# A change to a kernel

A Trainium2 kernel in Tile. Each change is traced through the code before it is run; then its result is given, and at the end why.

## The inputs

From the reference program:

~~~python
kernel_name = 'mk_xattn_ffn_d1_seqx_r2_6088c4'
~~~

The reference program's inputs, by name, type and shape:

~~~text
x: float32 [2, 2048, 512]
ctx_1024: float32 [2, 128, 512]
mask_Bx1xSxS2_fk0: float32 [2, 1, 2048, 128]
L0_xattn_wq_w: float32 [512, 512]
L0_xattn_wq_b: float32 [512]
L0_xattn_wk_w: float32 [512, 512]
L0_xattn_wk_b: float32 [512]
L0_xattn_wv_w: float32 [512, 512]
L0_xattn_wv_b: float32 [512]
L0_xattn_wo_w: float32 [512, 512]
L0_xattn_wo_b: float32 [512]
L0_ffn_w_freq_real: float32 [512, 512]
L0_ffn_w_freq_imag: float32 [512, 512]
L0_ffn_bias: float32 [512]
~~~

## The kernel

This version passes the check below.

~~~python
import math
from contextlib import ExitStack
import concourse.bass as bass
import concourse.tile as tile
from concourse import mybir
from concourse.masks import make_identity
from concourse._compat import with_exitstack
FP = mybir.dt.float32
AF = mybir.ActivationFunctionType
ALU = mybir.AluOpType
AX = mybir.AxisListType
P = 128
LN_EPS = 1e-5
MASKED = -1e9
UNIT = -MASKED
@with_exitstack
def kernel_body(
    ctx: ExitStack,
    tc: tile.TileContext,
    x: bass.AP,
    enc: bass.AP,
    mask: bass.AP,
    wq_w: bass.AP,
    wq_b: bass.AP,
    wk_w: bass.AP,
    wk_b: bass.AP,
    wv_w: bass.AP,
    wv_b: bass.AP,
    wo_w: bass.AP,
    wo_b: bass.AP,
    wf_re: bass.AP,
    wf_im: bass.AP,
    ffn_b: bass.AP,
    dft_cos: bass.AP,
    dft_sin: bass.AP,
    out: bass.AP,
):
    nc = tc.nc
    B, S, D = x.shape
    K = enc.shape[1]
    DH = 32
    H = D // DH
    NC = D // P
    NR = P // DH
    HH = H // 2
    TG = 4
    GQ = TG * P
    assert K == P and S % GQ == 0 and NC == 4 and NR == 4
    SCALE = 1.0 / math.sqrt(DH)
    const = ctx.enter_context(tc.tile_pool(name="const", bufs=1))
    big = ctx.enter_context(tc.tile_pool(name="big", bufs=1))
    work = ctx.enter_context(tc.tile_pool(name="work", bufs=2))
    small = ctx.enter_context(tc.tile_pool(name="small", bufs=4))
    ps_sc = ctx.enter_context(
        tc.tile_pool(name="ps_sc", bufs=2, space=bass.MemoryType.PSUM)
    )
    ps_tp = ctx.enter_context(
        tc.tile_pool(name="ps_tp", bufs=2, space=bass.MemoryType.PSUM)
    )
    ps_mm = ctx.enter_context(
        tc.tile_pool(name="ps_mm", bufs=2, space=bass.MemoryType.PSUM)
    )
    HD = D // 2
    HC = NC // 2
    def big_tile(tag, bufs, name):
        return big.tile([P, NC, D], FP, tag=tag, bufs=bufs, name=name)
    def chunks(rows):
        return rows.rearrange("(c p) n -> p c n", p=P)
    def const_tile(shape, name):
        return const.tile(shape, FP, tag=name, name=name)
    ident = const_tile([P, P], "ident")
    make_identity(nc, ident)
    ctx.enter_context(tc.manual_schedule())
    flip = const_tile([P, P], "flip")
    nc.vector.tensor_copy(flip, ident[:, P - 1 :: -1])
    power = const_tile([P, TG], "power")
    nc.vector.memset(power, -0.5)
    ngroups = B * S // GQ
    last = ngroups - 1
    def place(i):
        return divmod(i * GQ, S)
    rows, groups, masks = {}, {}, {}
    def load_rows(i):
        b, q0 = place(i)
        rows[i] = []
        for t in range(TG):
            xt = work.tile([P, D], FP, tag="rows", bufs=TG, name=f"rows_{i}_{t}")
            nc.sync.dma_start(xt, x[b, q0 + t * P : q0 + (t + 1) * P, :])
            rows[i].append(xt)
    def load_residual(i):
        b, q0 = place(i)
        xs = groups[i] = big_tile("x", 2, f"x_{i}")
        for t in range(TG):
            nc.sync.dma_start(xs[:, t, :], x[b, q0 + t * P : q0 + (t + 1) * P, :])
    def load_mask(i):
        b, q0 = place(i)
        mt = masks[i] = work.tile([P, TG, K], FP, tag="mask", name=f"mask_{i}")
        nc.sync.dma_start(
            mt, mask[b, 0, q0 : q0 + GQ, :].rearrange("(t p) k -> p t k", p=P)
        )
    bk = const_tile([P, NC], "bk")
    nc.scalar.dma_start(bk, wk_b.rearrange("(c p) -> p c", p=P))
    bq = const_tile([P, NC], "bq")
    nc.scalar.dma_start(bq, wq_b.rearrange("(c p) -> p c", p=P))
    wk = big_tile("qT", 2, "wk")
    wv = big_tile("qT", 2, "wv")
    wq = const_tile([P, NC, D], "wq")
    enc_sb = []
    for b in range(B):
        e = work.tile([P, D], FP, tag="norm", bufs=3, name=f"enc_{b}")
        nc.sync.dma_start(e, enc[b])
        enc_sb.append(e)
    nc.scalar.dma_start(wk, chunks(wk_w))
    load_rows(0)
    nc.scalar.dma_start(wq, chunks(wq_w))
    load_mask(0)
    nc.sync.dma_start(wv, chunks(wv_w))
    bv = const_tile([P, D], "bv")
    nc.sync.dma_start(bv, wv_b.partition_broadcast(P))
    wr = big_tile("x", 2, "wr")
    wi = big_tile("x", 2, "wi")
    row0 = work.tile([1, 2, D], FP, tag="w", bufs=5, name="row0")
    load_rows(1)
    nc.sync.dma_start(wr[:, :HC, :], chunks(wf_re[1 : HD + 1, :]))
    nc.sync.dma_start(wr[:, HC:, :], chunks(wf_re[HD:, :]))
    nc.sync.dma_start(row0[:, 0, :], wf_re[0:1, :])
    nc.sync.dma_start(row0[:, 1, :], wf_im[0:1, :])
    nc.sync.dma_start(wi[:, :HC, :], chunks(wf_im[1 : HD + 1, :]))
    nc.sync.dma_start(wi[:, HC:, :], chunks(wf_im[HD:, :]))
    dft = big_tile("pt", 6, "dft")
    nc.sync.dma_start(dft[:, :HC, :], chunks(dft_cos[HD:, :]))
    nc.sync.dma_start(dft[:, HC:, :], chunks(dft_sin[HD:, :]))
    wo = const_tile([P, NC, D], "wo")
    nc.sync.dma_start(wo, chunks(wo_w))
    bo = const_tile([P, D], "bo")
    nc.sync.dma_start(bo, wo_b.partition_broadcast(P))
    bf = const_tile([P, D], "bf")
    nc.sync.dma_start(bf, ffn_b.partition_broadcast(P))
    def transpose_rows(dst, src, name, eng):
        ps = ps_tp.tile([P, NC, P], FP, tag="tp", name=f"tp_{name}")
        for c in range(NC):
            nc.tensor.transpose(ps[:, c, :], src[:, c * P : (c + 1) * P], ident)
        if eng is nc.scalar:
            nc.scalar.copy(dst, ps)
        else:
            eng.tensor_copy(dst, ps)
    def chain(name, lhs, rhs, width=D):
        ps = ps_mm.tile([P, D], FP, tag="mm", name=name)
        for c in range(NC):
            nc.tensor.matmul(
                ps[:, :width], lhs(c), rhs(c), start=(c == 0), stop=(c == NC - 1)
            )
        return ps[:, :width]
    def statistics(xt, mv, name):
        st = small.tile([P, 6], FP, tag="st", name=f"st_{name}")
        nc.vector.bn_stats(st, xt)
        nc.vector.bn_aggr(mv, st)
    def inverse_deviations(rstd, var):
        nc.gpsimd.tensor_scalar(rstd, var, LN_EPS, None, ALU.add)
        nc.gpsimd.tensor_tensor(rstd, rstd, power[:, : rstd.shape[1]], ALU.pow)
    def normalize(dst, src, mv, rstd):
        nc.vector.tensor_scalar(
            dst, src, mv[:, 0:1], rstd, ALU.subtract, ALU.mult
        )
    rels, stats, xnTs, qTs = {}, {}, {}, {}
    def relative(i):
        rels[i] = []
        for t in range(TG):
            d = work.tile([P, D], FP, tag="rel", bufs=4, name=f"rel_{i}_{t}")
            xt = rows[i][t]
            nc.gpsimd.tensor_scalar(d, xt, xt[:, 0:1], None, ALU.subtract)
            rels[i].append(d)
    def query_statistics(i, first, end):
        if first == 0:
            mv = small.tile([P, TG, 2], FP, tag="mv", name=f"mv_{i}")
            rstd = small.tile([P, TG], FP, tag="rstd", name=f"rstd_{i}")
            stats[i] = mv, rstd
        mv, rstd = stats[i]
        for t in range(first, end):
            statistics(rels[i][t], mv[:, t, :], f"a{i}_{t}")
        if end == TG:
            inverse_deviations(rstd, mv[:, :, 1])
    def query_norm(i, t):
        mv, rstd = stats[i]
        normalize(rels[i][t], rels[i][t], mv[:, t, :], rstd[:, t : t + 1])
    def query_transposes(i, t):
        if t == 0:
            xnTs[i] = big_tile("xnT", 1, f"xnT_{i}")
        transpose_rows(
            xnTs[i][:, :, t * P : (t + 1) * P], rels[i][t], f"a{i}_{t}", nc.scalar
        )
    class Queries:
        def __init__(self, i, g):
            self.i, self.g = i, g
        def pe(self):
            i, g = self.i, self.g
            if g == 0:
                qTs[i] = big_tile("qT", 2, f"qT_{i}")
            self.ps = chain(
                f"q_{i}_{g}",
                lambda c: wq[:, c, g * P : (g + 1) * P],
                lambda c: xnTs[i][:, c, :],
            )
        def evict(self):
            nc.scalar.activation(
                qTs[self.i][:, self.g, :],
                self.ps,
                AF.Identity,
                bias=bq[:, self.g : self.g + 1],
            )
        on_vector = False
    weights = {}
    def scores(i, t):
        b = place(i)[0]
        sc = [
            ps_sc.tile([P, 2, NC, K], FP, tag="sc", name=f"sc_{i}_{t}_{hf}")
            for hf in range(2)
        ]
        for g in range(NC):
            for r in range(NR):
                rows = slice(r * DH, (r + 1) * DH)
                nc.tensor.matmul(
                    sc[r // 2][:, r % 2, g, :],
                    qTs[i][rows, g, t * P : (t + 1) * P],
                    kT[rows, g, b * K : (b + 1) * K],
                    start=True,
                    stop=True,
                )
        return sc
    class Softmax:
        def __init__(self, i, t, hf, sc):
            self.n = f"{i}_{t}_{hf}"
            self.sc = sc
            self.mrow = masks[i][:, t, :].unsqueeze(1).to_broadcast([P, HH, K])
        def masked(self):
            self.w = work.tile([P, HH, K], FP, tag="w", bufs=5, name=f"w_{self.n}")
            nc.vector.tensor_tensor(
                self.w, self.sc.rearrange("p r g k -> p (r g) k"), self.mrow, ALU.mult
            )
        def maxima(self):
            w = self.w
            nc.vector.scalar_tensor_tensor(w, w, 0.0, w, ALU.is_equal, ALU.subtract)
            self.nmax = small.tile([P, HH], FP, tag="nmax", name=f"nmax_{self.n}")
            nc.vector.tensor_reduce(self.nmax, w, AX.X, ALU.min)
            nc.vector.tensor_scalar(self.nmax, self.nmax, UNIT, None, ALU.mult)
        def exponentials(self):
            w = self.w
            self.den = small.tile([P, HH], FP, tag="den", name=f"den_{self.n}")
            for h in range(HH):
                nc.scalar.activation(
                    w[:, h, :],
                    w[:, h, :],
                    AF.Exp,
                    bias=self.nmax[:, h : h + 1],
                    scale=-UNIT,
                    accum_out=self.den[:, h : h + 1],
                )
        def divided(self):
            w = self.w
            rden = small.tile([P, HH], FP, tag="rden", name=f"rden_{self.n}")
            nc.vector.reciprocal(rden, self.den)
            nc.gpsimd.tensor_tensor(
                w, w, rden.unsqueeze(2).to_broadcast([P, HH, K]), ALU.mult
            )
    pts = {}
    def transposed_weights(i, t, first, end):
        if t == 0 and first == 0:
            pts[i] = [big_tile("pt", 6, f"pt_{i}_{g}") for g in range(NC)]
        ws = weights[i, t]
        for g in range(first, end):
            ps = ps_tp.tile([P, NR, P], FP, tag="tp", name=f"tpw_{i}_{t}_{g}")
            for r in range(NR):
                nc.tensor.transpose(
                    ps[:, r, :], ws[r // 2].w[:, (r % 2) * NC + g, :], ident
                )
            nc.scalar.copy(pts[i][g][:, :, t * P : (t + 1) * P], ps)
    cTs = {}
    def context(i, first, end):
        b = place(i)[0]
        if first == 0:
            cTs[i] = big_tile("cT", 1, f"cT_{i}")
        cT = cTs[i]
        for g in range(first, end):
            ps = ps_mm.tile([P, GQ], FP, tag="mm", name=f"c_{i}_{g}")
            for r in range(NR):
                h = g * NR + r
                nc.tensor.matmul(
                    ps[r * DH : (r + 1) * DH, :],
                    v[:, b, h * DH : (h + 1) * DH],
                    pts[i][g][:, r, :],
                    start=True,
                    stop=True,
                )
            nc.scalar.copy(cT[:, g, :], ps)
    def output_bias(i):
        xs = groups[i]
        for t in range(TG):
            nc.gpsimd.tensor_tensor(xs[:, t, :], xs[:, t, :], bo, ALU.add)
    fstats = {}
    class Project:
        def __init__(self, i, t):
            self.i, self.t = i, t
        def pe(self):
            i, t = self.i, self.t
            self.ps = chain(
                f"o_{i}_{t}",
                lambda c: cTs[i][:, c, t * P : (t + 1) * P],
                lambda c: wo[:, c, :],
            )
        def evict(self):
            xt = groups[self.i][:, self.t, :]
            nc.vector.tensor_tensor(xt, self.ps, xt, ALU.add)
        on_vector = True
    def ffn_statistics(i, t):
        n = f"f{i}_{t}"
        mv = small.tile([P, 2], FP, tag="mvf", name=f"mv_{n}")
        rstd = small.tile([P, 1], FP, tag="rstdf", name=f"rstd_{n}")
        statistics(groups[i][:, t, :], mv, n)
        inverse_deviations(rstd, mv[:, 1:2])
        fstats[i, t] = mv, rstd
    norms, nTs = {}, {}
    def ffn_norm(i, t):
        xt = groups[i][:, t, :]
        mv, rstd = fstats.pop((i, t))
        n = work.tile([P, D], FP, tag="norm", bufs=3, name=f"norm_f{i}_{t}")
        normalize(n, xt, mv, rstd)
        nc.gpsimd.tensor_tensor(xt, xt, bf, ALU.add)
        norms[i, t] = n
    def ffn_transposes(i, t):
        nTs[i, t] = work.tile([P, NC, P], FP, tag="nT", name=f"nT_{i}_{t}")
        transpose_rows(nTs[i, t], norms.pop((i, t)), f"f{i}_{t}", nc.scalar)
    class Ffn:
        def __init__(self, i, t):
            self.i, self.t = i, t
        def pe(self):
            nT = nTs.pop((self.i, self.t))
            self.ps = chain(
                f"y_{self.i}_{self.t}",
                lambda c: nT[:, c, :],
                lambda c: m_ffn[:, c, :],
            )
        def evict(self):
            b, q0 = place(self.i)
            xt = groups[self.i][:, self.t, :]
            nc.vector.tensor_tensor(xt, self.ps, xt, ALU.add)
            nc.sync.dma_start(
                out[b, q0 + self.t * P : q0 + (self.t + 1) * P, :], xt
            )
        on_vector = True
    encT = work.tile([P, NC, B * K], FP, tag="w", bufs=5, name="encT")
    kT = const_tile([P, NC, B * K], "kT")
    v = const_tile([P, B, D], "v")
    def keys():
        for b in range(B):
            transpose_rows(
                encT[:, :, b * K : (b + 1) * K], enc_sb[b], f"enc_{b}", nc.scalar
            )
        for g in range(NC):
            ps = chain(
                f"k_{g}",
                lambda c: wk[:, c, g * P : (g + 1) * P],
                lambda c: encT[:, c, :],
                B * K,
            )
            nc.vector.tensor_scalar(
                kT[:, g, :], ps, bk[:, g : g + 1], SCALE / UNIT, ALU.add, ALU.mult
            )
    class Values:
        def __init__(self, b):
            self.b = b
        def pe(self):
            self.ps = chain(
                f"v_{self.b}",
                lambda c: encT[:, c, self.b * K : (self.b + 1) * K],
                lambda c: wv[:, c, :],
            )
        def evict(self):
            nc.vector.tensor_tensor(v[:, self.b, :], self.ps, bv, ALU.add)
        on_vector = True
    m_ffn = const_tile([P, NC, D], "m_ffn")
    half = big_tile("pt", 6, "half")
    cols = big.tile([P, 4, HC, HD], FP, tag="cT", bufs=1, name="cols")
    class FoldRows:
        def __init__(self, name, t, other, sign, c):
            self.name, self.t, self.other, self.sign = name, t, other, sign
            self.c = c
        def pe(self):
            t, c = self.t, self.c
            self.low = ps_mm.tile([P, D], FP, tag="mm", name=f"low_{self.name}_{c}")
            nc.tensor.matmul(
                self.low, flip, t[:, HC - 1 - c, :], start=True, stop=True
            )
        def evict(self):
            t, c = self.t, self.c
            total, high = t[:, HC - 1 - c, :], t[:, HC + c, :]
            nc.vector.tensor_tensor(total, self.low, high, ALU.add)
            if c == 0:
                nc.vector.tensor_copy(total[0:1, :], high[0:1, :])
            nc.vector.tensor_tensor(high, high, self.low, ALU.subtract)
            if c == 0:
                nc.vector.tensor_scalar(
                    high[0:1, :], row0[:, self.other, :], self.sign, None, ALU.mult
                )
        on_vector = True
    def fold_columns():
        nc.vector.memset(dft[0:1, HC, :], 1.0)
        up, down = slice(HD + 1, D), slice(HD - 1, 0, -1)
        rp, rm, ip, im = wr[:, :HC, :], wr[:, HC:, :], wi[:, :HC, :], wi[:, HC:, :]
        for k, (x1, x2, op, first) in enumerate(
            (
                (rp[:, :, up], rp[:, :, down], ALU.add, rp[:, :, HD : HD + 1]),
                (im[:, :, up], im[:, :, down], ALU.add, im[:, :, HD : HD + 1]),
                (ip[:, :, down], ip[:, :, up], ALU.subtract, rp[:, :, 0:1]),
                (rm[:, :, up], rm[:, :, down], ALU.subtract, im[:, :, 0:1]),
            )
        ):
            nc.vector.tensor_tensor(cols[:, k, :, 1:], x1, x2, op)
            nc.vector.tensor_copy(cols[:, k, :, 0:1], first)
    class Half:
        def __init__(self, what, g):
            self.what, self.g = what, g
        def pe(self):
            what, g = self.what, self.g
            self.ps = chain(
                f"half_{what}_{g}",
                lambda i: cols[
                    :,
                    2 * what + i // HC,
                    HC - 1 - i if i < HC else i - HC,
                    g * P : (g + 1) * P,
                ],
                lambda i: dft[:, i, :],
            )
        def evict(self):
            nc.scalar.copy(half[:, self.what * HC + self.g, :], self.ps)
        on_vector = False
    class FfnMatrix:
        def __init__(self, g):
            self.g = g
        def pe(self):
            g = self.g
            self.ps = chain(
                f"m_{g}",
                lambda i: half[:, i, g * P : (g + 1) * P],
                lambda i: dft[:, i, :],
            )
        def evict(self):
            nc.scalar.mul(m_ffn[:, self.g, :], self.ps, 1.0 / D)
        on_vector = False
    carried = []
    def run(job):
        job.pe()
        job.evict()
    def call(work):
        for f, *args in work:
            f(*args)
    def slot(i, t, chains, turned=None, early=(), pool=(), on_a=(), on_b=(), on_c=(), end=()):
        first, second, third = chains
        sc = scores(i, t)
        halves = weights[i, t] = [Softmax(i, t, hf, sc[hf]) for hf in range(2)]
        halves[0].masked()
        while carried:
            carried.pop(0).evict()
        call(pool)
        call(early)
        halves[0].maxima()
        def start(job):
            if job:
                job.pe()
                if not job.on_vector:
                    job.evict()
        def finish(job):
            if job and job.on_vector:
                job.evict()
        start(first)
        if turned:
            transposed_weights(*turned, 0, NC // 2)
        halves[0].exponentials()
        halves[1].masked()
        finish(first)
        call(on_a)
        halves[1].maxima()
        start(second)
        if turned:
            transposed_weights(*turned, NC // 2, NC)
        halves[1].exponentials()
        halves[0].divided()
        finish(second)
        call(on_b)
        if third:
            third.pe()
            if end:
                third.evict()
            else:
                carried.append(third)
        call(end)
        halves[1].divided()
        call(on_c)
    relative(0)
    query_statistics(0, 0, TG)
    keys()
    for t in range(TG):
        query_norm(0, t)
        query_transposes(0, t)
    for g in range(NC):
        run(Queries(0, g))
    relative(1)
    query_statistics(1, 0, TG)
    for t in range(TG):
        query_norm(1, t)
    folds = [
        FoldRows(name, w, other, sign, c)
        for name, w, other, sign in (("wr", wr, 1, -1.0), ("wi", wi, 0, 1.0))
        for c in range(HC)
    ]
    halves_of = [Half(what, g) for what in range(2) for g in range(HC)]
    m = [FfnMatrix(g) for g in range(NC)]
    none = [None] * TG
    for i in range(ngroups):
        p, pp, n, nn = i - 1, i - 2, i + 1, i + 2
        has_n, has_nn = n <= last, nn <= last
        q = [Queries(n, g) for g in range(NC)] if has_n else none
        q_nn = Queries(nn, 0) if has_nn else None
        o = [Project(p, t) for t in range(TG)] if p >= 0 else none
        f_pp = [Ffn(pp, t) for t in range(TG)] if pp >= 0 else none
        f_p = Ffn(p, 0) if p >= 0 else None
        if i == 0:
            first, second = [Values(0), Values(1), q[0]], [q[1], q[2], q[3]]
            third, fourth = halves_of[:3], [halves_of[3], m[0], q_nn]
        else:
            if i == 1:
                first, second = [m[1], m[2], q[1]], [q[2], q[3], m[3]]
            else:
                first, second = [f_pp[1], f_pp[2], q[1]], [q[2], q[3], f_pp[3]]
            third, fourth = o[:3], [o[3], f_p, q_nn]
        def ahead(*work):
            return list(work) if has_nn else []
        def behind(*work):
            return list(work) if p >= 0 else []
        def before(*work):
            return list(work) if pp >= 0 else []
        call(ahead((load_rows, nn)))
        if has_n:
            load_mask(n)
        call(before((load_residual, p)))
        slot(
            i,
            0,
            first,
            turned=(p, TG - 1) if p >= 0 else None,
            early=(
                [(query_transposes, n, t) for t in range(TG)]
                if i == 0
                else before((ffn_transposes, pp, 1), (ffn_transposes, pp, 2))
            ),
            pool=ahead((relative, nn)),
            on_b=before((ffn_norm, pp, 3)) + ahead((query_statistics, nn, 0, 2)),
            end=behind((context, p, 0, 2)),
        )
        slot(
            i,
            1,
            second,
            turned=(i, 0),
            early=behind((context, p, 2, NC)) + before((ffn_transposes, pp, 3)),
            pool=behind((output_bias, p)) if p > 0 else [],
            on_b=ahead((query_statistics, nn, 2, TG)),
            on_c=ahead((query_norm, nn, 0), (query_norm, nn, 1)),
            end=[(run, job) for job in folds] + [(fold_columns,)] if i == 0 else [],
        )
        if i == 0:
            load_residual(0)
        slot(
            i,
            2,
            third,
            turned=(i, 1),
            early=ahead((query_transposes, nn, 0), (query_transposes, nn, 1)),
            pool=behind((output_bias, p)) if p == 0 else [],
            on_b=behind((ffn_statistics, p, 0))
            + ahead((query_norm, nn, 2), (query_norm, nn, 3)),
            on_c=behind((ffn_statistics, p, 1), (ffn_norm, p, 0)),
        )
        slot(
            i,
            3,
            fourth,
            turned=(i, 2),
            early=ahead((query_transposes, nn, 2), (query_transposes, nn, 3))
            + behind((ffn_transposes, p, 0)),
            on_a=behind((ffn_statistics, p, 2)),
            on_b=behind((ffn_statistics, p, 3), (ffn_norm, p, 1)),
            on_c=behind((ffn_norm, p, 2)),
        )
    while carried:
        carried.pop(0).evict()
    p = last - 1
    load_residual(last)
    f = [Ffn(p, t) for t in range(TG)]
    ffn_transposes(p, 1)
    ffn_transposes(p, 2)
    run(f[1])
    ffn_norm(p, 3)
    run(f[2])
    ffn_transposes(p, 3)
    output_bias(last)
    run(f[3])
    transposed_weights(last, TG - 1, 0, NC)
    context(last, 0, NC)
    o = [Project(last, t) for t in range(TG)]
    f = [Ffn(last, t) for t in range(TG)]
    for t in range(2):
        run(o[t])
        ffn_statistics(last, t)
        ffn_norm(last, t)
    for t in range(TG):
        ffn_transposes(last, t)
        if t + 2 < TG:
            run(o[t + 2])
            ffn_statistics(last, t + 2)
            ffn_norm(last, t + 2)
        run(f[t])
_INS = [
    "x",
    "ctx_1024",
    "mask_Bx1xSxS2_fk0",
    "L0_xattn_wq_w",
    "L0_xattn_wq_b",
    "L0_xattn_wk_w",
    "L0_xattn_wk_b",
    "L0_xattn_wv_w",
    "L0_xattn_wv_b",
    "L0_xattn_wo_w",
    "L0_xattn_wo_b",
    "L0_ffn_w_freq_real",
    "L0_ffn_w_freq_imag",
    "L0_ffn_bias",
]
def kernel(**inputs):
    import numpy as np
    import concourse.bacc as bacc
    from concourse.bass_utils import run_bass_kernel_spmd
    arrays = {f"in_{n}_dram": np.ascontiguousarray(inputs[n]) for n in _INS}
    d = arrays["in_x_dram"].shape[-1]
    turn = np.arange(d)
    angle = 2.0 * np.pi * (np.outer(turn, turn) % d) / d
    arrays["dft_cos_dram"] = np.cos(angle).astype(np.float32)
    arrays["dft_sin_dram"] = np.sin(angle).astype(np.float32)
    nc = bacc.Bacc("TRN2", target_bir_lowering=False, num_devices=1)
    args = [
        nc.dram_tensor(n, a.shape, mybir.dt.from_np(a.dtype), kind="ExternalInput").ap()
        for n, a in arrays.items()
    ]
    shape = arrays["in_x_dram"].shape
    args.append(nc.dram_tensor("out_0_dram", shape, FP, kind="ExternalOutput").ap())
    with tile.TileContext(nc) as tc:
        kernel_body(tc, *args)
    r = run_bass_kernel_spmd(nc, [arrays], core_ids=[0])
    return r.results[0]["out_0_dram"]
~~~

## The check

Each version is built for the chip and then run in the instruction-level simulator with its race detector on. The run must end, and the outputs must be finite and agree with the reference within bounds. A version can fail by a data race, a semaphore race, a deadlock, NaN or inf, wrong values, a read of memory that it has not written, or a refusal by the build. The simulator fills memory that was never written with NaN and refuses most reads of bytes that still belong to an earlier tile. Tile gives a tile its slot at its first write; tiles of one tag take their slots in the order in which the code first writes them, while other ready work may be reordered; a deadlock over slots is found when the kernel is built. The race detector takes semaphore waits and drains, with what follows from them, as order. Queue order serves between TensorE's matmuls and transposes, except in the row-tile case below; on another engine it does not order a compute instruction's write after an earlier compute instruction's read, whatever the distance. It also counts as data races, when nothing orders them, two engines on one PSUM bank and 32-partition quadrant, reads included; two matmuls from different row tiles of one tiling mode into one bank and quadrant; and two Pool instructions in which different Q7 cores both read or both write the same 16 partitions, the cores being counted from each operand's start partition. A wait on an engine's compute instruction covers its earlier compute instructions. Most reads of SBUF or PSUM bytes last written under another tensor's name are refused, padding included.

## Change 1, to the kernel above

~~~diff
--- before.py
+++ after.py
@@ -114,19 +114,19 @@
     load_rows(0)
     nc.scalar.dma_start(wq, chunks(wq_w))
     load_mask(0)
+    wr = big_tile("x", 2, "wr")
+    wi = big_tile("x", 2, "wi")
+    row0 = work.tile([1, 2, D], FP, tag="w", bufs=5, name="row0")
+    nc.sync.dma_start(row0[:, 0, :], wf_re[0:1, :])
+    nc.sync.dma_start(row0[:, 1, :], wf_im[0:1, :])
+    nc.sync.dma_start(wr[:, :HC, :], chunks(wf_re[1 : HD + 1, :]))
+    nc.sync.dma_start(wr[:, HC:, :], chunks(wf_re[HD:, :]))
+    nc.sync.dma_start(wi[:, :HC, :], chunks(wf_im[1 : HD + 1, :]))
+    nc.sync.dma_start(wi[:, HC:, :], chunks(wf_im[HD:, :]))
+    load_rows(1)
     nc.sync.dma_start(wv, chunks(wv_w))
     bv = const_tile([P, D], "bv")
     nc.sync.dma_start(bv, wv_b.partition_broadcast(P))
-    wr = big_tile("x", 2, "wr")
-    wi = big_tile("x", 2, "wi")
-    row0 = work.tile([1, 2, D], FP, tag="w", bufs=5, name="row0")
-    load_rows(1)
-    nc.sync.dma_start(wr[:, :HC, :], chunks(wf_re[1 : HD + 1, :]))
-    nc.sync.dma_start(wr[:, HC:, :], chunks(wf_re[HD:, :]))
-    nc.sync.dma_start(row0[:, 0, :], wf_re[0:1, :])
-    nc.sync.dma_start(row0[:, 1, :], wf_im[0:1, :])
-    nc.sync.dma_start(wi[:, :HC, :], chunks(wf_im[1 : HD + 1, :]))
-    nc.sync.dma_start(wi[:, HC:, :], chunks(wf_im[HD:, :]))
     dft = big_tile("pt", 6, "dft")
     nc.sync.dma_start(dft[:, :HC, :], chunks(dft_cos[HD:, :]))
     nc.sync.dma_start(dft[:, HC:, :], chunks(dft_sin[HD:, :]))
@@ -163,12 +163,12 @@
             dst, src, mv[:, 0:1], rstd, ALU.subtract, ALU.mult
         )
     rels, stats, xnTs, qTs = {}, {}, {}, {}
-    def relative(i):
+    def relative(i, eng):
         rels[i] = []
         for t in range(TG):
             d = work.tile([P, D], FP, tag="rel", bufs=4, name=f"rel_{i}_{t}")
             xt = rows[i][t]
-            nc.gpsimd.tensor_scalar(d, xt, xt[:, 0:1], None, ALU.subtract)
+            eng.tensor_scalar(d, xt, xt[:, 0:1], None, ALU.subtract)
             rels[i].append(d)
     def query_statistics(i, first, end):
         if first == 0:
@@ -178,7 +178,9 @@
         mv, rstd = stats[i]
         for t in range(first, end):
             statistics(rels[i][t], mv[:, t, :], f"a{i}_{t}")
-        if end == TG:
+        if i == 0:
+            inverse_deviations(rstd[:, first:end], mv[:, first:end, 1])
+        elif end == TG:
             inverse_deviations(rstd, mv[:, :, 1])
     def query_norm(i, t):
         mv, rstd = stats[i]
@@ -351,6 +353,7 @@
     kT = const_tile([P, NC, B * K], "kT")
     v = const_tile([P, B, D], "v")
     def keys():
+        nc.vector.tensor_scalar(bk, bk, SCALE / UNIT, None, ALU.mult)
         for b in range(B):
             transpose_rows(
                 encT[:, :, b * K : (b + 1) * K], enc_sb[b], f"enc_{b}", nc.scalar
@@ -362,8 +365,8 @@
                 lambda c: encT[:, c, :],
                 B * K,
             )
-            nc.vector.tensor_scalar(
-                kT[:, g, :], ps, bk[:, g : g + 1], SCALE / UNIT, ALU.add, ALU.mult
+            nc.scalar.activation(
+                kT[:, g, :], ps, AF.Identity, bias=bk[:, g : g + 1], scale=SCALE / UNIT
             )
     class Values:
         def __init__(self, b):
@@ -403,7 +406,6 @@
                 )
         on_vector = True
     def fold_columns():
-        nc.vector.memset(dft[0:1, HC, :], 1.0)
         up, down = slice(HD + 1, D), slice(HD - 1, 0, -1)
         rp, rm, ip, im = wr[:, :HC, :], wr[:, HC:, :], wi[:, :HC, :], wi[:, HC:, :]
         for k, (x1, x2, op, first) in enumerate(
@@ -496,23 +498,26 @@
         call(end)
         halves[1].divided()
         call(on_c)
-    relative(0)
-    query_statistics(0, 0, TG)
     keys()
+    relative(0, nc.vector)
+    for t in range(TG):
+        query_statistics(0, t, t + 1)
     for t in range(TG):
         query_norm(0, t)
         query_transposes(0, t)
-    for g in range(NC):
-        run(Queries(0, g))
-    relative(1)
-    query_statistics(1, 0, TG)
-    for t in range(TG):
-        query_norm(1, t)
     folds = [
         FoldRows(name, w, other, sign, c)
         for name, w, other, sign in (("wr", wr, 1, -1.0), ("wi", wi, 0, 1.0))
         for c in range(HC)
     ]
+    for g in range(NC):
+        run(Queries(0, g))
+        run(folds[g])
+    fold_columns()
+    relative(1, nc.gpsimd)
+    query_statistics(1, 0, TG)
+    for t in range(TG):
+        query_norm(1, t)
     halves_of = [Half(what, g) for what in range(2) for g in range(HC)]
     m = [FfnMatrix(g) for g in range(NC)]
     none = [None] * TG
@@ -553,7 +558,7 @@
                 if i == 0
                 else before((ffn_transposes, pp, 1), (ffn_transposes, pp, 2))
             ),
-            pool=ahead((relative, nn)),
+            pool=ahead((relative, nn, nc.gpsimd)),
             on_b=before((ffn_norm, pp, 3)) + ahead((query_statistics, nn, 0, 2)),
             end=behind((context, p, 0, 2)),
         )
@@ -566,10 +571,10 @@
             pool=behind((output_bias, p)) if p > 0 else [],
             on_b=ahead((query_statistics, nn, 2, TG)),
             on_c=ahead((query_norm, nn, 0), (query_norm, nn, 1)),
-            end=[(run, job) for job in folds] + [(fold_columns,)] if i == 0 else [],
         )
         if i == 0:
             load_residual(0)
+            nc.vector.memset(dft[0:1, HC, :], 1.0)
         slot(
             i,
             2,
@@ -581,6 +586,8 @@
             + ahead((query_norm, nn, 2), (query_norm, nn, 3)),
             on_c=behind((ffn_statistics, p, 1), (ffn_norm, p, 0)),
         )
+        if i == last:
+            load_residual(last)
         slot(
             i,
             3,
@@ -595,7 +602,6 @@
     while carried:
         carried.pop(0).evict()
     p = last - 1
-    load_residual(last)
     f = [Ffn(p, t) for t in range(TG)]
     ffn_transposes(p, 1)
     ffn_transposes(p, 2)
~~~

### Trace

**Step 1. Hunks in order.**
- Loads: `wr`, `wi` (tag x), `row0` (tag w) and their DMAs move ahead of `load_rows(1)`; `wv` and `bv` now follow it on the sync queue.
- `relative(i, eng)`: the engine becomes an argument.
- `query_statistics`: for `i == 0` the deviations are computed per slice.
- `keys`: `bk` is pre-scaled on Vector, and the `kT` eviction moves to `nc.scalar.activation`.
- `fold_columns`: the `dft[0:1, HC, :]` memset leaves it.
- Prologue: `keys()` goes first, `relative(0, nc.vector)` next, then statistics one tile at a time. Folds interleave with `Queries(0, g)`, and `fold_columns()` runs before `relative(1, nc.gpsimd)`.
- Slot call: `relative` gets `nc.gpsimd`.
- Slot 1: `end=` is dropped. The memset follows `load_residual(0)`.
- `load_residual(last)` moves from the tail to just before slot 3 of the last group.

**Step 2. Can the sync queue block on rows?** Tag rows has 4 slots. `load_rows(0)` fills all four, so `load_rows(1)` waits for the four reads in `relative(0, nc.vector)`. `wv`, `bv`, `dft`, `wo`, `bo` and `bf` stand behind it. The Vector work ahead of those reads is the `flip` copy, the `power` memset and the `bk` multiply; the last needs only the scalar-queue `bk` load. `relative(0)` needs rows_0, which were issued earlier. `keys()` on TensorE and ScalarE needs `enc` (sync, earlier) and `wk` (scalar queue). Nothing up to `relative(0)` needs `wv` or `dft`, so there is no cycle.

**Step 3. Do the folds wait on something behind that point?** `run(folds[0])` needs `wr` and `flip`; folds 2 and 3 need `wi`; `c == 0` needs `row0`. All of these are now issued before `load_rows(1)` and wait for no slot: tag x has 2 free slots, and tag w has 5 with `row0` as first writer. `len(folds)` is 2*HC = 4 = NC, so `folds[g]` covers every fold in the old order: wr c=0, wr c=1, wi c=0, wi c=1. `fold_columns()` follows all four.

**Step 4. PSUM in the prologue.** Tag mm has 2 slots of one bank. The order is q_0_0, low_wr_0, q_0_1, low_wr_1, and so on. q_0_1 reuses the slot of q_0_0, whose ScalarE eviction was written immediately. low_wr_1 reuses low_wr_0 after its Vector reads, the last being `high - self.low`. Each release lies earlier in the code. The two live groups are in different banks, so the Vector reads and TensorE writes do not meet in one. PSUM remains 4 + 2 + 2 = 8 banks.

**Step 5. Tag x over the run.** wr and wi take both slots, and their last readers are in `fold_columns()`. x_0 is first written after slot 1 of i=0, when wr is free; x_1 at i=2 takes the other. A middle trip, i=3, writes x_2 over x_0, whose last use was the carried `Ffn(0,3)` evicted in slot 2 of i=2.

Last trip: could x_last arrive too soon? At its start `load_residual(p)` writes x_{last-1}, leaving x_{last-2} and x_{last-1} live. `f_pp[3]` runs as third of slot 1, is carried, and evicts in slot 2 through `while carried`, where its out DMA is issued too. The new load stands before slot 3, so every access of x_{last-2} is already written, and its out DMA is ahead on the same queue. The skill's DMA page warns that queue order does not order two DMAs; here it is the slot release, depending on all accessors, that makes the load wait for that DMA's completion. If last were 1, x_1 would take the other weight slot, free since `fold_columns()`. Readers of `groups[last]` begin at `output_bias(last)` in the tail, after the load.

**Step 6. Dropping `end` in slot 1 of i=0.** With `end` empty, `third` is appended to `carried` instead of evicted. third is `q[3]`. Slot 2 calls `scores(0, 2)`, which reads qT_0 and not qT_1, then `halves[0].masked()`, then evicts q[3] before any new mm tile is made. Only one mm slot is held meanwhile. `query_transposes(2, 0)` writes xnT_2 into the single xnT slot; its last reader `q[3].pe` is already issued. `scores(1, 0)`, first reader of qT_1 column group 3, comes much later. Closed.

**Step 7. Memset of dft.** The sine half's first row, dft[0, HC], must be ones before `Half` reads it. The readers are `halves_of[0]` as first of slot 2, and later ones. The memset is written between slots 1 and 2, after the dft DMA, so both dependencies go the right way. Neither `fold_columns` nor anything in slots 0 and 1 reads dft.

**Step 8. cols, half, pt and w.** `cols` gets the single cT slot earlier. Its last reader is `halves_of[3]` in slot 3 of i=0, and cT_0 is first written in slot 0 of i=1. Tag pt has dft, four pt_0 tiles and half, which is 6 slots. Tag w: row0 now dies in the prologue and encT in slot 0 with `Values(1)`, so pressure on its 5 slots falls.

**Step 9. Tags rel, qT and xnT.** rel_1 is written by `relative(1, nc.gpsimd)` after `query_transposes(0, t)` for all t. qT_0 takes the slot of wk, whose four chains ended in `keys()`. qT_1 waits for wv; both `Values` chains precede q[0]'s eviction. These orders survive.

**Step 10. Sliced statistics.** `mv[:, first:end, 1]` is [128, 1], `rstd[:, first:end]` is [128, 1], and `power[:, :1]` matches. For t=0 the tiles are made because first == 0; for t=1..3 `stats[0]` exists. GpSimd reads column t after that tile's `bn_aggr`, a cross-engine dependency on a Tile tile. The in-place pow after the add works on the same partitions, each core on its own 16. `query_norm(0, t)` then finds all four columns written.

**Step 11. Vector `relative`.** Input, scalar `xt[:, 0:1]` and output are fp32 SBUF tiles starting at partition 0; the output is a separate tile, so a two-port mode meets no overlap. This and every other Vector instruction of the kernel start their SBUF inputs at partition 0, so the quadrant hang condition does not arise.

**Step 12. Keys arithmetic.** Old: (ps + bk) * c with c = SCALE/UNIT, about 1.77e-10. New: ps * c + (bk * c). The skill's ScalarE page gives `out = func(scale * in + bias)` with one rounding, and a [P,1] bias is allowed. ScalarE may read PSUM. The products are far above the subnormal range, so only rounding of order 1e-7 relative changes. Is bk scaled twice? `keys()` is called once, with the multiply before the loop over g, and no other code reads bk. Exact-zero scores that `is_equal` would take for masked are no likelier than before.

**Step 13. Names and capacity.** `folds`, `run`, `row0`, `cols` and `flip` are all defined before the new uses. Every call of `relative` passes an engine. No tile grows.

**Step 14. Weighing.** The riskiest new access is the early write of x_last into x_{last-2}'s slot. `carried.pop(0).evict()` in slot 2 of the last trip closes it, together with the slot release. The next riskiest, the dft memset, lies before slot 2's first `Half`. No fault was found, so the forecast is a pass.

Verdict before the run: it passes the check (chance of passing: 90 in 100).

### Result

The version passed the check.

## Why change 1 passed

A near version deadlocked:

~~~text
DeadlockException: Deadlock detected!
Tile x_7_4267 (needed by I-4268, InstDMACopy from kernel.py::94) is waiting for a slot of tag 'x' of pool 'big' (bufs=2); all of that tag's slots are held by x_5_3541, x_6_4030.
If the tiles on a line above must be live at the same time, raise bufs= for their tag or give some of them another tag.
  line 662, in kernel: with tile.TileContext(nc) as tc:
~~~

From that version to this one:

~~~diff
--- before.py
+++ after.py
@@ -576,6 +576,4 @@
             load_residual(0)
             nc.vector.memset(dft[0:1, HC, :], 1.0)
-        if i == last:
-            load_residual(last)
         slot(
             i,
@@ -589,4 +587,6 @@
             on_c=behind((ffn_statistics, p, 1), (ffn_norm, p, 0)),
         )
+        if i == last:
+            load_residual(last)
         slot(
             i,
~~~

The fragile place is the moved `load_residual(last)`. Tag x has two slots. In the last trip `load_residual(p)` writes x_6, while x_5 is still needed: its last uses are the eviction of `f_pp[3]` and the out DMA inside it. `f_pp[3]` is third in slot 1, where `end` is empty, so `carried.append(third)` postpones the eviction to `while carried` / `carried.pop(0).evict()` in slot 2.

The near version wrote `load_residual(last)` before slot 2. Its message says x_7 waits for tag x while x_5 and x_6 hold both slots. The release of x_5 needs the eviction's out DMA, written after that load on the same sync queue under `tc.manual_schedule()`. That out DMA sits behind the blocked load; the message does not name that pair.

The passing version writes the load after slot 2. By then every access of x_5 is already written, and x_7 takes its slot once the out DMA has finished. x_6 keeps the other slot until its last eviction and out DMA, in the tail's first `run(f[3])`.

The rule is that, under `tc.manual_schedule()`, a tile's slot must be releasable without any access that is written on the same queue after the first write that needs it, or that waits for such a one. It follows from the stated slot behaviour and the written order that `tc.manual_schedule()` keeps on each engine, and the message fits it. The near version yields no program.

On a chip. No chip run of this version is shown, and a pass in the simulator leaves that open.

The trace in hindsight. Step 5 decided it: it placed the last use of x_{last-2} in the carried eviction of slot 2 and the new load before slot 3. The message's x_5, x_6 and x_7 match with last = 7. Recounts hold: 4 + 2 + 2 = 8 PSUM banks, four folds for NC = 4, six pt tiles, SCALE/UNIT about 1.77e-10. The result settles, in the simulator, the doubts about the earlier weight loads in steps 2 and 3, the carried q[3] in step 6, the moved memset in step 7 and the rescaled key bias in step 12. No deciding line was left out.

To carry over. Under `tc.manual_schedule()`, when a load into a two-slot tag is moved earlier, find the last written access of the tile two back, including an eviction deferred through a list such as `carried` and its output DMA, and check that it is written before the load, or at least neither stands behind the load on the same queue nor waits for an access that does.
